# A change to a kernel

A Trainium2 kernel in raw Bass. Each change is traced through the code before it is run; then its result is given, and at the end why.

## The inputs

From the reference program:

~~~python
kernel_name = 'mk_xattn_ffn_d1_seqx_r4_336b1c'
~~~

The reference program's inputs, by name, type and shape:

~~~text
x: float32 [8, 256, 256]
ctx_1024: float32 [8, 256, 256]
L0_xattn_W_q: float32 [256, 256]
L0_xattn_W_k: float32 [256, 256]
L0_xattn_W_v: float32 [256, 256]
L0_xattn_b_v: float32 [256]
L0_xattn_W_o: float32 [256, 256]
L0_xattn_b_o: float32 [256]
L0_ffn_wg: float32 [256, 8]
L0_ffn_w1: float32 [8, 256, 1024]
L0_ffn_b1: float32 [8, 1024]
L0_ffn_w2: float32 [8, 1024, 256]
L0_ffn_b2: float32 [8, 256]
~~~

## The kernel

This version passes the check below. Parts that the changes do not touch are left out, as marked.

~~~python
import struct
from contextlib import ExitStack
import concourse.bass as bass
from concourse import mybir
P = 128
F32 = mybir.dt.float32
F32R = mybir.dt.float32r
BF16 = mybir.dt.bfloat16
I32 = mybir.dt.int32
U32 = mybir.dt.uint32
ALU = mybir.AluOpType
ACT = mybir.ActivationFunctionType
AX_X = mybir.AxisListType.X
HEADS = 16
HD = 16
# ... lines 16 to 21 stand in the diff
MASKED = -1e38
UNITS = 3 * GROUPS
EXPERTS = 8
TOPK = 2
BUFS = 3
# ... lines 27 to 29 left out
def wait_alone(eng, started, semaphore, value):
    if not isinstance(value, int):
        value = eng.to_reg(value)
    eng.wait_ge(started, 1)
    eng.wait_ge(semaphore, value)
def attention(nc, sem, sb, persist, x, ctx_in, Wq, Wk, Wv, bv, Wo, bo, wg, w1, b1, w2, b2, xn_rows, out):
# ... lines 36 to 42 stand in the diff
    max_bank = [ps[:, 0, :], ps[:, 1, :]]
    prob_score = ps[:, 3:6, :].rearrange("p a b -> p (a b)")
    value_bank = ps[:, 7, :]
    bank = [ps[:, 2, :], ps[:, 6, :]]
    first_bank = [ps[:, 3, :], ps[:, 4, :], ps[:, 5, :]]
# ... lines 48 to 75 left out
    Qs = [sb(f"Qs{b}", [P, HEADS, S], BF16) for b in range(BUFS)]
    Ks = [sb(f"Ks{b}", [P, HEADS, S], BF16) for b in range(BUFS)]
    V = [sb(f"V{q}", [P, 2, HEADS, VW], F32) for q in range(2)]
# ... lines 79 to 81 left out
    PT = [sb(f"PT{g}", [P, HPG * (S + P)], F32) for g in range(2)]
    OT = sb("OT", [P, GROUPS, S], F32)
    rec = sb("rec", [P, 2, HEADS], F32)
    attn = sb("attn", [P, 2, HEADS, HD], F32)
    aT_hi = sb("aT_hi", [P, 2, S], F32R)
# ... lines 87 to 92 stand in the diff
    x0_loaded, x1_loaded, x2_loaded, x_loaded = sem("x0_loaded"), sem("x1_loaded"), sem("x2_loaded"), sem("x_loaded")
# ... lines 94 to 96 left out
    const_tmp, const_ready, ones_ready, v_padded = sem("const_tmp"), sem("const_ready"), sem("ones_ready"), sem("v_padded")
# ... lines 98 to 107 left out
    q_zeroed = [sem(f"q_zeroed{b}") for b in range(BUFS)]
    k_filled = [sem(f"k_filled{b}") for b in range(BUFS)]
    a_done, max_done, nm_ready, nmT_done, nmT_ready = (sem(n) for n in ("a_done", "max_done", "nm_ready", "nmT_done", "nmT_ready"))
    b_done, exp_done, mask_done, av_done, ot_ready = (sem(n) for n in ("b_done", "exp_done", "mask_done", "av_done", "ot_ready"))
    ott_done, rec_ready, norm_done = sem("ott_done"), sem("rec_ready"), sem("norm_done")
    at_done, aT_hi_ready, aT_lo_ready, op_done = sem("at_done"), sem("aT_hi_ready"), sem("aT_lo_ready"), sem("op_done")
# ... lines 114 to 119 stand in the diff
    xn_tiles = xn_rows.rearrange("(b t p) m -> b p t m", t=2, p=P)
    def steps(step):
        for s in range(B + 1):
            step(s)
    def proj_part(s):
        return s + 2 < B
    def max_part(s):
        return -1 <= s < B - 1
    def score_part(s):
        return 0 <= s < B
    def out_part(s):
        return s >= 1
    def max_unit(u):
        g, part = divmod(u, 3)
# ... lines 134 to 146 left out
    with block:
# ... lines 148 to 203 left out
        def _(pool):
# ... lines 205 to 215 left out
            def split_rest(rest, part, rest_ready, m_ready, l_ready, stacked, n):
# ... lines 217 to 221 left out
                pool.tensor_tensor(part["l"][:, :, :].rearrange("p a b -> p (a b)"), rest[:, :, :].rearrange("p a b -> p (a b)"),
                                   part["m"][:, :, :].rearrange("p a b -> p (a b)"), ALU.subtract).then_inc(l_ready, 1)
            def mask_constants():
                pool.memset(identb[:, :], 1.0).then_inc(const_tmp, 1)
                pool.memset(mask0[:, :, :], 0.0).then_inc(const_tmp, 1)
                pool.memset(mask1[:, :, :], 0.0).then_inc(const_tmp, 1)
                pool.wait_ge(const_tmp, 4)
                pool.affine_select(identb[:, :], identb[:, :], [[-1, P]], ALU.is_equal, 0.0, base=0, channel_multiplier=1).then_inc(const_ready, 1)
                pool.affine_select(mask1[:, :, :], mask1[:, :, :], [[0, 2], [-1, P]], ALU.is_gt, MASKED, base=0, channel_multiplier=1).then_inc(const_ready, 1)
                pool.affine_select(mask0[:, :, :], mask0[:, :, :], [[0, HPG], [-1, P]], ALU.is_gt, MASKED, base=0, channel_multiplier=1).then_inc(const_tmp, 1)
                pool.wait_ge(const_tmp, 5)
# ... lines 233 to 249 stand in the diff
                pool.tensor_scalar(ve[:, 1, :], mv[:, :, 0], -1.0, None, ALU.mult).then_inc(done, 1)
                wait_alone(pool, started, done, 4 * n + 2)
# ... lines 252 to 257 stand in the diff
                pool.wait_ge(xn_ready, 2 * (n + 1))
                if first(n, 1):
                    pool.wait_ge(small_loaded, 48)
                xs = x_all[:, bass.ds(2 * n, 2), :]
                pool.tensor_tensor(xs, xs, bo_bc[:, :].unsqueeze(1).broadcast_to([P, 2, D]), ALU.add).then_inc(xbo_ready, 1)
# ... lines 263 to 279 left out
            def step(s):
# ... lines 281 to 284 left out
                if score_part(s):
# ... lines 286 to 291 stand in the diff
                    mask(s, 1)
# ... lines 293 to 297 left out
                if s + 3 < B:
# ... lines 299 to 322 left out
        def _(act):
# ... lines 324 to 339 left out
            def normalise(dst, n, mean_scale, done):
                for t in range(2):
                    x_tile = x_all[:, bass.ds(2 * n + t, 1), :].rearrange("p a m -> p (a m)")
                    act.activation(dst[:, t, :], x_tile, ACT.Identity, bias=mean_scale[:, 1, t:t + 1],
                                   scale=mean_scale[:, 0, t:t + 1]).then_inc(done, 1)
# ... lines 345 to 384 left out
            def normalise_x2(s):
                act.wait_ge(ln2_pow, 4 * s)
                act.wait_ge(x2n_stored, 16 * s)
                normalise(x2n, s - 1, rs2, x2n_ready)
# ... lines 389 to 394 stand in the diff
                    act.wait_ge(max_stacked, 16 * (s + 1))
                act.activation(nmT[:, :], bank[1][0:2 * HEADS, 0:S], ACT.Copy).then_inc(nmT_ready, 1)
                wait_alone(act, started, nmT_ready, s + 2)
                act.dma_start(Qs[(s + 1) % BUFS][ROWS:ROWS + 2, :, :], nmT[:, :]).then_inc(max_stacked, 16)
            def step(s):
                if B - 3 < s < B:
# ... lines 401 to 418 left out
                    prefetch(s - (B - 2) + 2)
                else:
                    if proj_part(s) and s > 0:
# ... lines 422 to 427 stand in the diff
                        round_queries(s)
# ... lines 429 to 431 left out
                    elif score_part(s):
# ... lines 433 to 475 left out
        def _(dve):
# ... lines 477 to 516 left out
            def normalise(s, t):
                dve.wait_ge(ott_done, 2 * (s - 1) + t + 1)
                heads = bank[1 - t].rearrange("p (h c) -> p h c", c=VW)
                dve.reciprocal(rec[:, t, :], heads[:, :, HD]).then_inc(rec_ready, 1)
                dve.wait_ge(rec_ready, 2 * (s - 1) + t + 1)
                dve.tensor_tensor(attn[:, t], heads[:, :, 0:HD], rec[:, t, :].unsqueeze(2).broadcast_to([P, HEADS, HD]),
                                  ALU.mult).then_inc(norm_done, 1)
# ... lines 524 to 532 left out
            def add_output(s):
                x2 = x_all[:, bass.ds(2 * (s - 1), 2), :]
                dve.wait_ge(op_done, s)
                dve.wait_ge(xbo_ready, s)
                dve.tensor_tensor(x2, bank[1].rearrange("p (t m) -> p t m", t=2), x2, ALU.add).then_inc(x2_ready, 1)
                wait_alone(dve, started, x2_ready, s)
                norm_stats(x2, st2, mv2, ln2_stats, s - 1)
# ... lines 540 to 549 left out
            def logits(s):
                dve.wait_ge(rt_done, s)
                dve.tensor_copy(lg[:, :, :], bank[0][:, 0:2 * EXPERTS].rearrange("p (t e) -> p t e", t=2)).then_inc(lg_ready, 1)
                top_two(s - 1)
            def split_maxima(s):
                dve.wait_ge(max_done, UNITS * (s + 2))
# ... lines 556 to 558 left out
                dve.wait_ge(nm_ready, 2 * (s + 1) + 1)
# ... lines 560 to 565 stand in the diff
                split_lo(cT_lo, cT_hi, c_sb[s % 2][:, :, :].rearrange("p a b -> p (a b)"), cT_hi_ready, s + 3, cT_lo_ready)
# ... lines 567 to 570 left out
            def split_attention(s):
                split_lo(aT_lo, aT_hi, bank[1], aT_hi_ready, s, aT_lo_ready)
            def step(s):
                if B - 3 < s < B:
# ... lines 575 to 585 left out
                    if out_part(s):
                        add_output(s)
                    if max_part(s):
# ... lines 589 to 591 left out
                        maxima(s, 5)
# ... lines 593 to 598 stand in the diff
                    split_queries(s)
# ... lines 600 to 662 left out
            add_value_bias(0)
# ... lines 664 to 669 stand in the diff
                Q, K = Qs[(s + 1) % BUFS], Ks[(s + 1) % BUFS]
                for u in (2 * pair, 2 * pair + 1):
# ... lines 672 to 676 left out
                    if not (first(s, 0) and u < 2):
                        pe.wait_ge(max_done, UNITS * (s + 1) + u - 1)
# ... lines 679 to 686 left out
            def b_scores(s, g):
# ... lines 688 to 696 left out
                for hh in range(HPG):
                    h = HPG * g + hh
                    last = pe.matmul(prob_score[:, HPG * S + hh * P:HPG * S + (hh + 1) * P], Ks[s % BUFS][:, h, P:S], Qs[s % BUFS][:, h, P:S],
# ... lines 700 to 716 left out
            def turn_values(s, t):
                if t == 0:
                    pe.wait_ge(ot_ready, 2 * s)
                    if not (s > B - 1):
                        pe.wait_ge(nmT_ready, s + 1)
                elif max_part(s):
                    pe.wait_ge(v_ready, s + 2)
                elif not score_part(s):
                    pe.wait_ge(lg_ready, s - 1)
                for g in range(GROUPS):
                    last = pe.transpose(bank[1 - t][:, g * P:(g + 1) * P], OT[:, g, t * P:(t + 1) * P], ident[:, :])
                last.then_inc(ott_done, 1)
# ... lines 729 to 744 left out
            def turn_attention(s):
                pe.wait_ge(norm_done, 2 * s)
                turn(bank[1], lambda t: attn[:, t].rearrange("p h d -> p (h d)"), at_done)
            def turn_x2(s):
                pe.wait_ge(x2n_ready, 2 * s)
                if proj_part(s):
                    pe.wait_ge(q_rest_ready, s + 3)
                turn(bank[1], lambda t: x2n[:, t, :], x2t_done)
# ... lines 753 to 771 left out
            def project(to, n, hi, lo, done):
                for t in range(2):
                    m = 0
                    for k in range(2):
                        for a, w in ((hi, w_hi), (lo, w_hi), (hi, w_lo)):
                            m += 1
                            last = pe.matmul(to[:, t * D:(t + 1) * D], a[:, k, t * P:(t + 1) * P], w[:, n, k, :],
# ... lines 779 to 800 left out
            def outputs(s):
                pe.wait_ge(aT_lo_ready, s)
                if s == 1:
                    pe.wait_ge(w_lo_ready, 4)
                project(bank[1], 3, aT_hi, aT_lo, op_done)
            def router(s):
                pe.wait_ge(x2T_ready, s)
                if first(s, 2):
                    pe.wait_ge(small_loaded, 48)
                if proj_part(s):
                    pe.wait_ge(k_rest_ready, s + 3)
                elif max_part(s):
                    pe.wait_ge(v_ready, s + 2)
                for t in range(2):
                    for k in range(2):
# ... lines 816 to 823 stand in the diff
                    a_scores(s, 1)
# ... lines 825 to 946 left out
def experts(nc, sem, sb, persist, out, w1, b1, w2, b2, xn_rows):
    E, D, C, _ = w1.shape
# ... lines 949 to 975 stand in the diff
    part = sb("part", [P, 3, KT], BF16)
# ... lines 977 to 984 stand in the diff
    w2_lo = [sb(f"w2_lo{q}", [P, C, D], F32R) for q in range(2)]
    Xg = [sb(f"Xg{q}", [P, ST, D], F32) for q in range(2)]
    XT_hi = [sb(f"XT_hi{q}", [P, 2, CAP], F32R) for q in range(2)]
    XT_lo = [sb(f"XT_lo{q}", [P, 2, CAP], F32R) for q in range(2)]
    hr = [sb(f"hr{c}", [P, CAP], F32) for c in range(2)]
    h_hi = [sb(f"h_hi{c}", [P, CAP], F32R) for c in range(4)]
    h_lo = [sb(f"h_lo{c}", [P, CAP], F32R) for c in range(4)]
    Yb = sb("Yb", [P, ST, D], F32)
    Y = [sb(f"Y{q}", [P, ST, D], F32) for q in range(2)]
    counted, placed_a, placed_b, table_done = sem("counted"), sem("placed_a"), sem("placed_b"), sem("table_done")
    placed_k, ratio_ready = sem("placed_k"), sem("ratio_ready")
    gate_parts, in_gate_ready, gate_table_done, slot_gate_ready = (sem(n) for n in ("gate_parts", "in_gate_ready", "gate_table_done", "slot_gate_ready"))
    biased = sem("biased")
    gidx_ready, sidx_ready = sem("gidx_ready"), sem("sidx_ready")
    gathered = [[sem(f"gathered{q}_{j}") for j in range(ST)] for q in range(2)]
    scattered = [sem(f"scattered{q}") for q in range(2)]
    xt_done, xt_hi_ready, xt_lo_ready = sem("xt_done"), sem("xt_hi_ready"), sem("xt_lo_ready")
# ... lines 1002 to 1007 stand in the diff
    last_bank = [ps[:, 5, 0:D], ps[:, 6, 0:D], ps[:, 0, 0:D], ps[:, 1, 0:D]]
    def half_of(small, spare, e, c):
        if e < E - 1 or c < 4:
# ... lines 1011 to 1016 left out
    out_rows = out.rearrange("b s m -> (b s) m")
# ... lines 1018 to 1026 left out
    def static(e, n):
        return isinstance(e, int) and e >= n
    block = nc.Block()
    with block:
        @block.sync
        def _(sp):
            def step(e, q, it):
# ... lines 1034 to 1043 left out
                sp.dma_start(b2_bc[q][:, :], b2[bass.ds(e + 2, 1), :].broadcast_to([P, D])).then_inc(biases_loaded[q], 16)
            steps(step)(sp)
            for q in range(2):
                sp.wait_ge(scattered[q], 16 * ST * (E // 2))
# ... lines 1048 to 1076 stand in the diff
            act.activation(ratio[:, :], dl_all[:, :], ACT.Exp).then_inc(ratio_ready, 1)
            def split_weights(e, q, it):
                act.wait_ge(weights_loaded[q], 32 * (it + 1))
                if not (isinstance(e, int) and e < 2):
                    act.wait_ge(f2_part, C * (e - 1))
                for k in range(2):
                    act.activation(w1_hi[q][:, k], raw1[q][:, k], ACT.Copy).then_inc(wh_ready, 1)
                for k in range(2):
                    act.activation(w2_hi[q][:, 4 * k:4 * k + 4], raw2[q][:, 4 * k:4 * k + 4], ACT.Copy).then_inc(wh_ready, 1)
# ... lines 1086 to 1091 left out
            def step(e, q, it):
                act.wait_ge(biases_loaded[q], 32 * (it + 1))
                for c in range(C):
# ... lines 1095 to 1097 left out
                    elif not (isinstance(e, int) and e < 1):
                        act.wait_ge(hl_ready, C * e + c - 1)
                    act.activation(hr[c % 2][:, :], h_bank[c % 4], ACT.Relu, bias=b1_sb[q][:, c:c + 1]).then_inc(hr_ready, 1)
                    if c == 1 and not static(e, E - 1):
                        split_weights(e + 1, 1 - q, it + q)
# ... lines 1103 to 1109 stand in the diff
        @block.vector
        def _(dve):
            chain = [0]
            def then(ins):
# ... lines 1114 to 1154 stand in the diff
                    dve.tensor_tensor(w1_lo[q][:, n], raw1[q][:, n], w1_hi[q][:, n].bitcast(F32), ALU.subtract).then_inc(wl_ready, 1)
# ... lines 1156 to 1159 left out
            def turn_rows(e, q):
                for k in range(2):
# ... lines 1162 to 1170 stand in the diff
                        dve.wait_ge(f2_part, C * e + c - 3)
# ... lines 1172 to 1174 left out
                    if c % 2 and not static(e, E - 1):
# ... lines 1176 to 1186 stand in the diff
                        dve.tensor_tensor(Yb[:, j, :], last_bank[j], b2_bc[q][:, :], ALU.add).then_inc(biased, 1)
                        wait_alone(dve, started, biased, 2 * e + j + 1)
                        dve.tensor_scalar(Y[q][:, j, :], Yb[:, j, :], slot_gate[:, ST * e + j:ST * e + j + 1], None, ALU.mult).then_inc(y_ready, 1)
                    return
                dve.wait_ge(f2_part, C * (e + 1))
                for n in range(2):
                    dve.tensor_tensor(Yb[:, 2 * n:2 * n + 2, :], y_bank[n].rearrange("p (j m) -> p j m", j=2),
                                      b2_bc[q][:, :].unsqueeze(1).broadcast_to([P, 2, D]), ALU.add).then_inc(biased, 1)
                for j in range(ST):
# ... lines 1196 to 1205 left out
            for n in range(3):
                dve.tensor_copy(part[:, n, :], left).then_inc(gate_parts, 1)
                if n < 2:
                    dve.wait_ge(gate_parts, 2 * n + 1)
                    dve.tensor_tensor(rest[:, n, :], left, part[:, n, :], ALU.subtract).then_inc(gate_parts, 1)
# ... lines 1211 to 1213 left out
            steps(step)(dve)
# ... lines 1215 to 1233 stand in the diff
                    pe.wait_ge(gathered[q][j], 16 * (it + 1))
                    for k in range(2):
                        last = pe.transpose(xt_bank[:, k, j * P:(j + 1) * P], Xg[q][:, j, k * P:(k + 1) * P], ident[:, :])
                last.then_inc(xt_done, 1)
            def step(e, q, it):
                def layer1(c):
                    if c == 0:
                        pe.wait_ge(wl_ready, 4 * (e + 1))
# ... lines 1242 to 1248 stand in the diff
                            pe.wait_ge(xt_lo_ready, 2 * e + k + 1)
                        for w, a in ((w1_hi, XT_hi), (w1_lo, XT_hi), (w1_hi, XT_lo)):
                            n += 1
                            last = pe.matmul(h_bank[c % 4], w[q][:, k, c, :], a[q][:, k, :], start=(n == 1), stop=(n == 6))
                    last.then_inc(h_done, 1)
                def layer2(c):
                    pe.wait_ge(hl_ready, C * e + c + 1)
                    if c == 0 and not (isinstance(e, int) and e < 1):
                        pe.wait_ge(biased, 2 * e)
                    for j in range(ST):
                        for n, (a, w) in enumerate(((h_hi, w2_hi), (h_lo, w2_hi), (h_hi, w2_lo))):
                            last = pe.matmul(y_bank[j // 2][:, (j % 2) * D:(j % 2 + 1) * D], a[c % 4][:, j * P:(j + 1) * P], w[q][:, c, :],
                                             start=(c == 0 and n == 0 and j % 2 == 0), stop=(c == C - 1 and n == 2), skip_group_check=True)
                    last.then_inc(f2_part, 1)
                def last_layer2(j):
                    for c in range(C):
# ... lines 1265 to 1268 left out
                        for n, (a, w) in enumerate(((h_hi_of, w2_hi), (h_lo_of, w2_hi), (h_hi_of, w2_lo))):
                            last = pe.matmul(last_bank[j], a(e, c)[:, j * P:(j + 1) * P], w[q][:, c, :],
# ... lines 1271 to 1281 left out
                for c in range(C):
# ... lines 1283 to 1285 left out
                    if c == C - 4 and isinstance(e, int) and e < 1:
# ... lines 1287 to 1294 stand in the diff
            turn_rows(0, 0, 0)
            steps(step)(pe)
def program(nc, x, ctx_1024, Wq, Wk, Wv, bv, Wo, bo, wg, w1, b1, w2, b2, out):
    B, S, D = x.shape
    T = B * S
    C = w1.shape[2]
    KT = TOPK * T // P
    with ExitStack() as ctx:
        def sem(name):
            return ctx.enter_context(nc.semaphore(name))
        def sb(name, shape, dt):
            return ctx.enter_context(nc.sbuf_tensor(name, shape, dt))
        xn_rows = nc.dram_tensor("xn_rows", [T, D], F32, kind="Internal").ap()
        persist = {
            "x_all": sb("x_all", [P, T // P, D], F32),
            "ident": sb("ident", [P, P], F32),
            "dl_all": sb("dl_all", [P, T // P], F32),
# ... lines 1312 to 1318 stand in the diff
            "iota_k": sb("iota_k", [P, KT], F32),
            "iota_p": sb("iota_p", [P, 1], F32),
# ... lines 1321 to 1324 left out
            "ps": ctx.enter_context(nc.psum_tensor("ps", [P, 8, 512], F32)),
# ... lines 1326 to 1329 left out
        for part, args in ((attention, (x, ctx_1024, Wq, Wk, Wv, bv, Wo, bo, wg, w1, b1, w2, b2, xn_rows, out)),
                           (experts, (out, w1, b1, w2, b2, xn_rows))):
            with ExitStack() as own:
                part(nc, sem, lambda n, s, d: own.enter_context(nc.sbuf_tensor(n, s, d)), persist, *args)
# ... lines 1334 to 1345 left out
def kernel(**inputs):
# ... lines 1347 to 1352 left out
    for name in _INS:
        a = _np.ascontiguousarray(lay_out(name, _np.asarray(inputs[name])))
        arrays[f"in_{name}_dram"] = a
        args.append(nc.dram_tensor(f"in_{name}_dram", a.shape, _mybir.dt.from_np(a.dtype), kind="ExternalInput").ap())
# ... lines 1357 to 1360 left out
~~~

## The check

Each version is built for the chip and then run in the instruction-level simulator with its race detector on. The run must end, and the outputs must be finite and agree with the reference within bounds. A version can fail by a data race, a semaphore race, a deadlock, NaN or inf, wrong values, a read of memory that it has not written, or a refusal by the build. The simulator fills memory that was never written with NaN and refuses most reads of bytes that still belong to an earlier tile.

## Change 1, to the kernel above

~~~diff
--- before.py
+++ after.py
@@ -16,6 +16,7 @@
 HPG = 4
 GROUPS = HEADS // HPG
 VW = 32
+CAP = 512
 PARTS = P // HD
 ROWS = P - 2
 EPS = 1e-5
@@ -36,7 +37,7 @@
     B, S, D = x.shape
     x_all, ident, dl_all, expert_all, ps = (persist[k] for k in ("x_all", "ident", "dl_all", "expert_all", "ps"))
     raw1, raw2, b1_sb, b2_bc = (persist[k] for k in ("raw1", "raw2", "b1_sb", "b2_bc"))
-    tri, onesb, carry = (persist[k] for k in ("tri", "onesb", "carry"))
+    tri, onesb, in_slot, eq = (persist[k] for k in ("tri", "onesb", "in_slot", "eq"))
     iota_e, iota_s, iota_g, iota_k, iota_p = (persist[k] for k in ("iota_e", "iota_s", "iota_g", "iota_k", "iota_p"))
     started = persist["started"]
     weights_loaded, biases_loaded = persist["weights_loaded"], persist["biases_loaded"]
@@ -87,6 +88,17 @@
     aT_lo = sb("aT_lo", [P, 2, S], F32R)
     x2n = sb("x2n", [P, 2, D], F32)
     x2T = sb("x2T", [P, 2, S], F32)
+    TILES = 2 * B
+    EARLY = TILES - 2
+    SLOTS = TOPK * TILES
+    carry = sb("carry", [P, EXPERTS, TOPK, EARLY], F32)
+    onehot = sb("onehot", [P, EXPERTS, TOPK, EARLY], BF16)
+    up_to = sb("up_to", [P, EXPERTS, TOPK, EARLY], BF16)
+    base = sb("base", [P, EXPERTS, TOPK, EARLY], F32)
+    pos = sb("pos", [P, TOPK, EARLY], F32)
+    c3 = sb("c3", [P, TOPK, EARLY], F32)
+    spart = sb("spart", [P, TOPK, EARLY], BF16)
+    grp = sb("grp", [P, TOPK, EARLY], BF16)
     lg = sb("lg", [P, 2, EXPERTS], F32)
     top8 = sb("top8", [P, 2, 8], F32)
     idx8 = sb("idx8", [P, 2, 8], U32)
@@ -114,6 +126,12 @@
     x2_ready, ln2_stats, ln2_pow, x2n_ready, x2n_stored = (sem(n) for n in ("x2_ready", "ln2_stats", "ln2_pow", "x2n_ready", "x2n_stored"))
     x2t_done, x2T_ready, rt_done, lg_ready, top_ready, top_used = (sem(n) for n in ("x2t_done", "x2T_ready", "rt_done", "lg_ready", "top_ready", "top_used"))
     x2_stored = sem("x2_stored")
+    chained, onehot_ready, counted, eq_ready, in_slot_ready, in_tile_ready, early_done = (
+        sem(n) for n in ("early_chained", "early_onehot", "early_counted", "early_eq", "early_in_slot", "early_in_tile", "early_done"))
+    free = Qs[(B - 3) % BUFS][:, :, :].rearrange("p h t -> p (h t)")
+    in_tile = [free[:, n * TOPK * EARLY * SLOTS:(n + 1) * TOPK * EARLY * SLOTS].rearrange("p (k t g) -> p k t g", k=TOPK, g=SLOTS) for n in range(2)]
+    early_count = ps[:, 0, 0:EXPERTS * TOPK * EARLY].rearrange("p (n t) -> p n t", t=EARLY)
+    late_count = ps[:, 0, EXPERTS * TOPK * EARLY:EXPERTS * TOPK * TILES].rearrange("p (n t) -> p n t", t=2)
     x_tiles = x.rearrange("b (t p) m -> p (b t) m", p=P)
     ctx_tiles = ctx_in.rearrange("b (k p) t -> b p k t", p=P)
     out_tiles = out.rearrange("b (t p) m -> b p t m", p=P)
@@ -233,17 +251,17 @@
                 pool.memset(mask0[0:1, :, 0:1], 0.0).then_inc(const_ready, 1)
             def routing_constants():
                 exact = dict(allow_small_or_imprecise_dtypes=True)
-                pool.memset(tri[:, :], -1.0).then_inc(const_tmp, 1)
+                pool.memset(tri[:, :], 1.0).then_inc(const_tmp, 1)
                 pool.memset(onesb[:, :], 1.0).then_inc(const_tmp, 1)
-                pool.memset(carry[:, :, :], 1.0).then_inc(const_tmp, 1)
+                pool.memset(carry[:, :, :, :], 1.0).then_inc(const_tmp, 1)
                 pool.iota(iota_e[:, :], [[1, EXPERTS]], base=0, channel_multiplier=0, **exact).then_inc(const_tmp, 1)
                 pool.iota(iota_s[:, :], [[1, P]], base=0, channel_multiplier=0, **exact).then_inc(const_tmp, 1)
                 pool.iota(iota_g[:, :], [[1, iota_g.shape[1]]], base=0, channel_multiplier=0, **exact).then_inc(const_tmp, 1)
-                pool.iota(iota_k[:, :], [[1, iota_k.shape[1]]], base=1, channel_multiplier=0, **exact).then_inc(const_tmp, 1)
+                pool.iota(iota_k[:, :], [[0, TOPK], [P, TILES]], base=P, channel_multiplier=0, **exact).then_inc(const_tmp, 1)
                 pool.iota(iota_p[:, :], [[1, 1]], base=0, channel_multiplier=1, **exact).then_inc(const_tmp, 1)
                 pool.wait_ge(const_tmp, 8)
-                pool.affine_select(tri[:, :], tri[:, :], [[-1, P]], ALU.is_ge, 0.0, base=0, channel_multiplier=1).then_inc(const_tmp, 1)
-                pool.memset(carry[:, :, 0:1], 0.0).then_inc(const_tmp, 1)
+                pool.affine_select(tri[:, :], tri[:, :], [[1, P]], ALU.is_gt, 0.0, base=0, channel_multiplier=-1).then_inc(const_tmp, 1)
+                pool.memset(carry[:, :, :, 0:1], 0.0).then_inc(const_tmp, 1)
             def powers(n, stats, mv, ve, rs, done):
                 wait_alone(pool, started, stats, 4 * n + 4)
                 pool.tensor_scalar(ve[:, 0, :], mv[:, :, 1], EPS, None, ALU.add).then_inc(done, 1)
@@ -252,6 +270,10 @@
                 pool.tensor_tensor(rs[:, 0, :], ve[:, 0, :], half[:, :], ALU.pow).then_inc(done, 1)
                 wait_alone(pool, started, done, 4 * n + 3)
                 pool.tensor_tensor(rs[:, 1, :], ve[:, 1, :], rs[:, 0, :], ALU.mult).then_inc(done, 1)
+            def early_tiles():
+                pool.wait_ge(eq_ready, 1)
+                tiles = iota_k[:, :].rearrange("p (k t) -> p k t", k=TOPK)[:, :, 0:EARLY].unsqueeze(3).broadcast_to([P, TOPK, EARLY, SLOTS])
+                pool.tensor_tensor(in_tile[1], eq[:, :, 0:EARLY, :], tiles, ALU.mult).then_inc(in_tile_ready, 1)
             def norm_powers(n):
                 powers(n, ln1_stats, mv1[n % 2], ve1[n % 2], rs1[n % 2], ln1_pow)
             def add_bias(n):
@@ -286,6 +308,8 @@
                     mask(s, 0)
                 if B - 3 < s < B:
                     mask(s, 1)
+                if s == B:
+                    early_tiles()
                 if out_part(s):
                     powers(s - 1, ln2_stats, mv2, ve2, rs2, ln2_pow)
                 if score_part(s) and not B - 3 < s < B:
@@ -389,6 +413,10 @@
             def copy_x2(s):
                 act.wait_ge(x2t_done, s)
                 round_bank(x2T, bank[1]).then_inc(x2T_ready, 1)
+            def early_rows():
+                act.wait_ge(eq_ready, 1)
+                for k in range(TOPK):
+                    act.activation(in_tile[0][:, k], eq[:, k, 0:EARLY, :], ACT.Copy, scale=iota_p[:, 0:1]).then_inc(in_tile_ready, 1)
             def copy_maxima(s):
                 act.wait_ge(nmT_done, s + 2)
                 if not first(s, 0):
@@ -422,6 +450,8 @@
                         round_context(s)
                     if out_part(s):
                         round_attention(s)
+                    if s == B:
+                        early_rows()
                     if proj_part(s) and s > 0:
                         round_x(s)
                     if s == 0:
@@ -560,6 +590,36 @@
                 dve.tensor_tensor(nm_s[:, :, 1, :], nm[:, :, :], nm_s[:, :, 0, :], ALU.subtract).then_inc(nm_ready, 1)
             def split_x(s):
                 split_lo(xT_lo, xT_hi, bank[0], xT_hi_ready, s + 3, xT_lo_ready)
+            chain = [0]
+            def then(ins):
+                chain[0] += 1
+                ins.then_inc(chained, 1)
+                dve.wait_ge(chained, chain[0])
+            def early_onehot():
+                dve.wait_ge(top_used, 3 * (B - 1))
+                dve.tensor_tensor(onehot[:, :, :, :], expert_all[:, :, 0:EARLY].unsqueeze(1).broadcast_to([P, EXPERTS, TOPK, EARLY]),
+                                  iota_e[:, :].unsqueeze(2).unsqueeze(3).broadcast_to([P, EXPERTS, TOPK, EARLY]), ALU.is_equal).then_inc(onehot_ready, 1)
+                dve.wait_ge(onehot_ready, 1)
+                dve.tensor_tensor_scan(up_to[:, :, :, :].rearrange("p e k t -> p (e k t)"), carry[:, :, :, :].rearrange("p e k t -> p (e k t)"),
+                                       onehot[:, :, :, :].rearrange("p e k t -> p (e k t)"), 0.0, ALU.mult, ALU.add).then_inc(onehot_ready, 1)
+            def early_positions():
+                dve.wait_ge(counted, 1)
+                then(dve.tensor_tensor(base[:, :, :, :].rearrange("p e k t -> p (e k t)"), early_count.rearrange("p n t -> p (n t)"),
+                                       onehot[:, :, :, :].rearrange("p e k t -> p (e k t)"), ALU.mult))
+                then(dve.tensor_reduce(pos[:, :, :].rearrange("p k t -> p (k t)"), base[:, :, :, :].rearrange("p e k t -> p (k t) e"), AX_X, ALU.add))
+                then(dve.tensor_scalar(pos[:, 1, :], pos[:, 1, :], -1.0, float(CAP - 1), ALU.mult, ALU.add))
+                then(dve.tensor_scalar(c3[:, :, :], pos[:, :, :], float(P), None, ALU.is_ge))
+                for n in range(2, CAP // P):
+                    then(dve.scalar_tensor_tensor(c3[:, :, :], pos[:, :, :], float(n * P), c3[:, :, :], ALU.is_ge, ALU.add))
+            def early_groups():
+                then(dve.scalar_tensor_tensor(spart[:, :, :], c3[:, :, :], -float(P), pos[:, :, :], ALU.mult, ALU.add))
+                then(dve.scalar_tensor_tensor(grp[:, :, :], expert_all[:, :, 0:EARLY], float(CAP // P), c3[:, :, :], ALU.mult, ALU.add))
+                dve.tensor_tensor(eq[:, :, 0:EARLY, :], grp[:, :, :].unsqueeze(3).broadcast_to([P, TOPK, EARLY, SLOTS]),
+                                  iota_g[:, :].unsqueeze(1).unsqueeze(1).broadcast_to([P, TOPK, EARLY, SLOTS]), ALU.is_equal).then_inc(eq_ready, 1)
+            def early_slots(k, n):
+                cols = slice(n * EARLY // 2, (n + 1) * EARLY // 2)
+                dve.tensor_tensor(in_slot[:, k, cols, :], spart[:, k, cols].unsqueeze(2).broadcast_to([P, EARLY // 2, P]),
+                                  iota_s[:, :].unsqueeze(1).broadcast_to([P, EARLY // 2, P]), ALU.is_equal).then_inc(in_slot_ready, 1)
             def split_context(s):
                 if s > -2:
                     dve.wait_ge(v_done, s + 2)
@@ -593,6 +653,19 @@
                         split_maxima(s)
                     if out_part(s):
                         logits(s)
+                elif s == B:
+                    early_onehot()
+                    normalise(s, 0)
+                    normalise(s, 1)
+                    early_positions()
+                    split_attention(s)
+                    early_groups()
+                    early_slots(0, 0)
+                    add_output(s)
+                    early_slots(0, 1)
+                    early_slots(1, 0)
+                    early_slots(1, 1)
+                    logits(s)
                 elif s == 0:
                     maxima(s, 0)
                     maxima(s, 1)
@@ -664,6 +737,7 @@
             split_x(0)
             steps(step)
             dve.wait_ge(top_used, 3 * B)
+            dve.wait_ge(early_done, 1)
         @block.tensor
         def _(pe):
             def a_scores(s, pair):
@@ -816,8 +890,41 @@
                         last = pe.matmul(bank[0][:, t * EXPERTS:(t + 1) * EXPERTS], x2T[:, k, t * P:(t + 1) * P],
                                          wg_sb[:, k, :], start=(k == 0), stop=(k == 1))
                 last.then_inc(rt_done, 1)
+            def early_counts():
+                pe.wait_ge(onehot_ready, 1)
+                pe.wait_ge(max_done, UNITS * B)
+                oh = onehot[:, :, :, :].rearrange("p e k t -> p (e k) t")
+                sums = up_to[:, :, :, :].rearrange("p e k t -> p (e k) t")
+                pe.matmul(early_count, tri[:, :], oh, start=True, stop=True, skip_group_check=True)
+                pe.wait_ge(onehot_ready, 2)
+                pe.matmul(early_count[:, :, 1:EARLY], onesb[:, :], sums[:, :, 0:EARLY - 1], start=False, stop=True, skip_group_check=True)
+                for t in range(2):
+                    last = pe.matmul(late_count[:, :, t], onesb[:, :], sums[:, :, EARLY - 1], start=False, stop=True, skip_group_check=True)
+                last.then_inc(counted, 1)
+            def early_table(k, n):
+                if k == 0 and n == 0:
+                    pe.wait_ge(in_tile_ready, 3)
+                pe.wait_ge(in_slot_ready, 2 * k + n + 1)
+                for t in range(n * EARLY // 2, (n + 1) * EARLY // 2):
+                    for which in range(2):
+                        last = pe.matmul(ps[:, 1, k * SLOTS:(k + 1) * SLOTS], in_slot[:, k, t, :], in_tile[which][:, k, t, :],
+                                         start=(k == 0 and t == 0 and which == 0), stop=True, skip_group_check=True)
+                if k == 1 and n == 1:
+                    last.then_inc(early_done, 1)
             def step(s):
-                if s == 0:
+                if s == B:
+                    turn_values(s, 0)
+                    turn_values(s, 1)
+                    early_counts()
+                    turn_attention(s)
+                    outputs(s)
+                    early_table(0, 0)
+                    early_table(0, 1)
+                    turn_x2(s)
+                    router(s)
+                    early_table(1, 0)
+                    early_table(1, 1)
+                elif s == 0:
                     a_scores(s, 0)
                     queries(s)
                     b_scores(s, 0)
@@ -949,27 +1056,26 @@
     T = xn_rows.shape[0]
     TILES = T // P
     KT = TOPK * TILES
-    CAP = TOPK * T // E
+    EARLY = TILES - 2
+    assert CAP == TOPK * T // E
     ST = CAP // P
     SLOTS = E * ST
     ident, dl_all, expert_all, ps = (persist[k] for k in ("ident", "dl_all", "expert_all", "ps"))
     raw1, raw2, b1_sb, b2_bc = (persist[k] for k in ("raw1", "raw2", "b1_sb", "b2_bc"))
-    tri, onesb, carry = (persist[k] for k in ("tri", "onesb", "carry"))
+    tri, onesb, in_slot, eq = (persist[k] for k in ("tri", "onesb", "in_slot", "eq"))
     iota_e, iota_s, iota_g, iota_k, iota_p = (persist[k] for k in ("iota_e", "iota_s", "iota_g", "iota_k", "iota_p"))
     weights_loaded, biases_loaded, started = (persist[k] for k in ("weights_loaded", "biases_loaded", "started"))
-    onehot = sb("onehot", [P, E, KT], BF16)
-    base = sb("base", [P, E, KT], F32)
-    pos = sb("pos", [P, KT], F32)
-    c3 = sb("c3", [P, KT], F32)
-    spart = sb("spart", [P, KT], BF16)
-    grp = sb("grp", [P, KT], BF16)
-    in_slot = sb("in_slot", [P, KT, P], BF16)
-    in_tile = sb("in_tile", [P, KT, 2, SLOTS], BF16)
-    eq = sb("eq", [P, KT, SLOTS], BF16)
+    onehot = sb("late_onehot", [P, E, TOPK, 2], BF16)
+    base = sb("late_base", [P, E, TOPK, 2], F32)
+    pos = sb("late_pos", [P, TOPK, 2], F32)
+    c3 = sb("late_c3", [P, TOPK, 2], F32)
+    spart = sb("late_spart", [P, TOPK, 2], BF16)
+    grp = sb("late_grp", [P, TOPK, 2], BF16)
+    in_tile = [sb(f"late_in_tile{n}", [P, TOPK, 2, SLOTS], BF16) for n in range(2)]
+    empty = sb("empty", [P, SLOTS], F32)
+    second = sb("second", [P, SLOTS], F32)
     row = sb("row", [P, SLOTS], F32)
     adj = sb("adj", [P, SLOTS], F32)
-    from_row = sb("from_row", [P, SLOTS], F32)
-    to_row = sb("to_row", [P, SLOTS], F32)
     ratio = sb("ratio", [P, TILES], F32)
     den = sb("den", [P, TILES], F32)
     gates = sb("gates", [P, TOPK, TILES], F32)
@@ -977,8 +1083,10 @@
     rest = sb("rest", [P, 2, KT], F32)
     in_gate = sb("in_gate", [P, KT, 3, SLOTS], BF16)
     slot_gate = sb("slot_gate", [P, SLOTS], F32)
-    gather_idx = [sb(f"gather_idx{q}", [P, ST], I32) for q in range(2)]
-    scatter_idx = [sb(f"scatter_idx{q}", [P, ST], I32) for q in range(2)]
+    gather_idx = sb("gather_idx", [P, SLOTS], I32)
+    scatter_idx = sb("scatter_idx", [P, SLOTS], I32)
+    gate_sum = sb("gate_sum", [P, TOPK, SLOTS], F32)
+    gate_two = sb("gate_two", [P, SLOTS], F32)
     w1_hi = [sb(f"w1_hi{q}", [P, 2, C, P], F32R) for q in range(2)]
     w1_lo = [sb(f"w1_lo{q}", [P, 2, C, P], F32R) for q in range(2)]
     w2_hi = [sb(f"w2_hi{q}", [P, C, D], F32R) for q in range(2)]
@@ -1002,6 +1110,7 @@
     wh_ready, wl_ready = sem("wh_ready"), sem("wl_ready")
     h_done, hr_ready, hh_ready, hl_ready = sem("h_done"), sem("hr_ready"), sem("hh_ready"), sem("hl_ready")
     f2_part, last_y_done, y_ready = sem("f2_part"), sem("last_y_done"), sem("y_ready")
+    late_count = ps[:, 0, E * TOPK * EARLY:E * TOPK * TILES].rearrange("p (n t) -> p n t", t=2)
     xt_bank = ps[:, 0:2, :]
     h_bank = [ps[:, 2, :], ps[:, 3, :], ps[:, 4, :], ps[:, 7, :]]
     y_bank = [ps[:, 5, :], ps[:, 6, :]]
@@ -1048,29 +1157,30 @@
         @block.gpsimd
         def _(pool):
             def gather(e, q):
-                wait_alone(pool, started, gidx_ready, e + 1)
+                wait_alone(pool, started, gidx_ready, 1)
                 if not (isinstance(e, int) and e < 2):
                     wait_alone(pool, started, xt_done, e - 1)
                 for j in range(ST):
                     pool.indirect_dma_start(Xg[q][:, j, :], None, xn_rows[:, :],
-                                            bass.IndirectOffsetOnAxis(ap=gather_idx[q][:, j:j + 1], axis=0)).then_inc(gathered[q][j], 16)
+                                            bass.IndirectOffsetOnAxis(ap=gather_idx[:, ST * e + j:ST * e + j + 1], axis=0)).then_inc(gathered[q][j], 16)
             def step(e, q, it):
                 if not static(e, E - 2):
                     gather(e + 2, q)
-                pool.wait_ge(sidx_ready, e + 1)
+                pool.wait_ge(sidx_ready, 1)
                 if not (isinstance(e, int) and e < 1):
                     wait_alone(pool, started, scattered[1 - q], 16 * ST * (it + q))
                 for j in range(ST):
                     wait_alone(pool, started, y_ready, ST * e + j + 1)
-                    pool.indirect_dma_start(out_rows[:, :], bass.IndirectOffsetOnAxis(ap=scatter_idx[q][:, j:j + 1], axis=0),
+                    pool.indirect_dma_start(out_rows[:, :], bass.IndirectOffsetOnAxis(ap=scatter_idx[:, ST * e + j:ST * e + j + 1], axis=0),
                                             Y[q][:, j, :], None, bounds_check=T - 1, oob_is_err=False, compute_op=ALU.add).then_inc(scattered[q], 16)
             pool.wait_ge(placed_b, 1)
-            pool.tensor_tensor(in_tile[:, :, 1, :], eq[:, :, :], iota_k[:, :].unsqueeze(2).broadcast_to([P, KT, SLOTS]), ALU.mult).then_inc(placed_k, 1)
+            tiles = iota_k[:, :].rearrange("p (k t) -> p k t", k=TOPK)[:, :, EARLY:].unsqueeze(3).broadcast_to([P, TOPK, 2, SLOTS])
+            pool.tensor_tensor(in_tile[1][:, :, :, :], eq[:, :, EARLY:, :], tiles, ALU.mult).then_inc(placed_k, 1)
             gather(0, 0)
             gather(1, 1)
             pool.wait_ge(gate_parts, 5)
             for n in range(3):
-                pool.tensor_tensor(in_gate[:, :, n, :], eq[:, :, :], part[:, n, :].unsqueeze(2).broadcast_to([P, KT, SLOTS]), ALU.mult).then_inc(in_gate_ready, 1)
+                pool.tensor_tensor(in_gate[:, :, n, :], eq[:, :, :, :].rearrange("p k t g -> p (k t) g"), part[:, n, :].unsqueeze(2).broadcast_to([P, KT, SLOTS]), ALU.mult).then_inc(in_gate_ready, 1)
             steps(step)(pool)
         @block.scalar
         def _(act):
@@ -1103,7 +1213,8 @@
                 if not static(e, E - 1):
                     turn_rows(e + 1, 1 - q)
             act.wait_ge(placed_b, 1)
-            act.activation(in_tile[:, :, 0, :], eq[:, :, :], ACT.Copy, scale=iota_p[:, 0:1]).then_inc(placed_k, 1)
+            act.activation(in_tile[0][:, :, :, :].rearrange("p k t g -> p k (t g)"), eq[:, :, EARLY:, :].rearrange("p k t g -> p k (t g)"),
+                           ACT.Copy, scale=iota_p[:, 0:1]).then_inc(placed_k, 1)
             split_weights(0, 0, 0)
             turn_rows(0, 0)
             steps(step)(act)
@@ -1114,41 +1225,31 @@
                 chain[0] += 1
                 ins.then_inc(placed_a, 1)
                 dve.wait_ge(placed_a, chain[0])
-            queue = expert_all[:, :, :].rearrange("p k t -> p (k t)")
-            then(dve.tensor_tensor(onehot[:, :, :], queue.unsqueeze(1).broadcast_to([P, E, KT]),
-                                   iota_e[:, :].unsqueeze(2).broadcast_to([P, E, KT]), ALU.is_equal))
+            queue = expert_all[:, :, EARLY:]
+            then(dve.tensor_tensor(onehot[:, :, :, :], queue.unsqueeze(1).broadcast_to([P, E, TOPK, 2]),
+                                   iota_e[:, :].unsqueeze(2).unsqueeze(3).broadcast_to([P, E, TOPK, 2]), ALU.is_equal))
             dve.wait_ge(counted, 1)
-            not_before = ps[:, 0, 0:E * KT]
-            total = ps[:, 0, E * KT:2 * E * KT]
-            flat = base[:, :, :].rearrange("p e n -> p (e n)")
-            then(dve.tensor_tensor_scan(flat, carry[:, :, :].rearrange("p e n -> p (e n)"), total, 0.0, ALU.mult, ALU.add))
-            then(dve.tensor_tensor(flat, flat, not_before, ALU.add))
-            then(dve.tensor_tensor(flat, flat, onehot[:, :, :].rearrange("p e n -> p (e n)"), ALU.mult))
-            then(dve.tensor_reduce(pos[:, :], base[:, :, :].rearrange("p e n -> p n e"), AX_X, ALU.add))
-            then(dve.tensor_scalar(c3[:, :], pos[:, :], float(P), None, ALU.is_ge))
+            then(dve.tensor_tensor(base[:, :, :, :].rearrange("p e k t -> p (e k t)"), late_count.rearrange("p n t -> p (n t)"),
+                                   onehot[:, :, :, :].rearrange("p e k t -> p (e k t)"), ALU.mult))
+            then(dve.tensor_reduce(pos[:, :, :].rearrange("p k t -> p (k t)"), base[:, :, :, :].rearrange("p e k t -> p (k t) e"), AX_X, ALU.add))
+            then(dve.tensor_scalar(pos[:, 1, :], pos[:, 1, :], -1.0, float(CAP - 1), ALU.mult, ALU.add))
+            then(dve.tensor_scalar(c3[:, :, :], pos[:, :, :], float(P), None, ALU.is_ge))
             for n in range(2, ST):
-                then(dve.scalar_tensor_tensor(c3[:, :], pos[:, :], float(n * P), c3[:, :], ALU.is_ge, ALU.add))
-            then(dve.scalar_tensor_tensor(spart[:, :], c3[:, :], -float(P), pos[:, :], ALU.mult, ALU.add))
-            then(dve.scalar_tensor_tensor(grp[:, :], queue, float(ST), c3[:, :], ALU.mult, ALU.add))
-            dve.tensor_tensor(eq[:, :, :], grp[:, :].unsqueeze(2).broadcast_to([P, KT, SLOTS]),
-                              iota_g[:, :].unsqueeze(1).broadcast_to([P, KT, SLOTS]), ALU.is_equal).then_inc(placed_b, 1)
-            for n in range(KT // 8):
-                dve.tensor_tensor(in_slot[:, 8 * n:8 * n + 8, :], spart[:, 8 * n:8 * n + 8].unsqueeze(2).broadcast_to([P, 8, P]),
-                                  iota_s[:, :].unsqueeze(1).broadcast_to([P, 8, P]), ALU.is_equal).then_inc(placed_b, 1)
+                then(dve.scalar_tensor_tensor(c3[:, :, :], pos[:, :, :], float(n * P), c3[:, :, :], ALU.is_ge, ALU.add))
+            then(dve.scalar_tensor_tensor(grp[:, :, :], queue, float(ST), c3[:, :, :], ALU.mult, ALU.add))
+            dve.tensor_tensor(eq[:, :, EARLY:, :], grp[:, :, :].unsqueeze(3).broadcast_to([P, TOPK, 2, SLOTS]),
+                              iota_g[:, :].unsqueeze(1).unsqueeze(1).broadcast_to([P, TOPK, 2, SLOTS]), ALU.is_equal).then_inc(placed_b, 1)
+            then(dve.scalar_tensor_tensor(spart[:, :, :], c3[:, :, :], -float(P), pos[:, :, :], ALU.mult, ALU.add))
+            dve.tensor_tensor(in_slot[:, :, EARLY:, :], spart[:, :, :].unsqueeze(3).broadcast_to([P, TOPK, 2, P]),
+                              iota_s[:, :].unsqueeze(1).unsqueeze(1).broadcast_to([P, TOPK, 2, P]), ALU.is_equal).then_inc(placed_b, 1)
             dve.wait_ge(table_done, 1)
-            then(dve.tensor_scalar(row[:, :], ps[:, 1, SLOTS:2 * SLOTS], float(P), -float(P), ALU.mult, ALU.add))
-            then(dve.tensor_tensor(row[:, :], row[:, :], ps[:, 1, 0:SLOTS], ALU.add))
-            then(dve.tensor_scalar(adj[:, :], row[:, :], float(T), -float(T), ALU.is_ge, ALU.mult))
-            then(dve.tensor_tensor(row[:, :], row[:, :], adj[:, :], ALU.add))
-            then(dve.tensor_scalar(from_row[:, :], row[:, :], 0.0, None, ALU.max))
-            dve.tensor_copy(gather_idx[0][:, :], from_row[:, 0:ST]).then_inc(gidx_ready, 1)
-            dve.tensor_copy(gather_idx[1][:, :], from_row[:, ST:2 * ST]).then_inc(gidx_ready, 1)
-            then(dve.tensor_scalar(adj[:, :], row[:, :], 0.0, 1e6, ALU.is_lt, ALU.mult))
-            then(dve.tensor_tensor(to_row[:, :], row[:, :], adj[:, :], ALU.add))
-            def scatter_rows(e, q, it):
-                if not (isinstance(e, int) and e < 2):
-                    dve.wait_ge(scattered[q], 16 * ST * it)
-                dve.tensor_copy(scatter_idx[q][:, :], to_row[:, bass.ds(ST * e, ST)]).then_inc(sidx_ready, 1)
+            first_table, second_table = ps[:, 1, 0:SLOTS], ps[:, 1, SLOTS:2 * SLOTS]
+            then(dve.tensor_scalar(empty[:, :], first_table, 0.0, None, ALU.is_equal))
+            then(dve.tensor_tensor(second[:, :], empty[:, :], second_table, ALU.mult))
+            then(dve.tensor_tensor(row[:, :], second[:, :], first_table, ALU.add))
+            dve.tensor_scalar(gather_idx[:, :], row[:, :], -float(P), 0.0, ALU.add, ALU.max).then_inc(gidx_ready, 1)
+            then(dve.tensor_scalar(adj[:, :], row[:, :], 0.0, 1e6, ALU.is_equal, ALU.mult))
+            dve.scalar_tensor_tensor(scatter_idx[:, :], row[:, :], -float(P), adj[:, :], ALU.add, ALU.add).then_inc(sidx_ready, 1)
             def weights_part(e, q, n):
                 dve.wait_ge(wh_ready, 4 * e + n + 1)
                 if n < 2:
@@ -1162,9 +1263,6 @@
                     dve.wait_ge(xt_hi_ready, 2 * e + k + 1)
                     dve.tensor_tensor(XT_lo[q][:, k, :], xt_bank[:, k, :], XT_hi[q][:, k, :].bitcast(F32), ALU.subtract).then_inc(xt_lo_ready, 1)
             def step(e, q, it):
-                if not static(e, E - 2):
-                    dve.wait_ge(xt_done, e + 1)
-                    dve.tensor_copy(gather_idx[q][:, :], from_row[:, bass.ds(ST * (e + 2), ST)]).then_inc(gidx_ready, 1)
                 for c in range(C):
                     dve.wait_ge(hr_ready, C * e + c + 1)
                     if not (e < 1 and c < 4) and not (e == E - 1 and c >= 4):
@@ -1176,11 +1274,18 @@
                         weights_part(e + 1, 1 - q, c // 2)
                     if isinstance(e, int) and e < 1 and c == C - 1:
                         dve.wait_ge(gate_table_done, 1)
-                        dve.tensor_reduce(slot_gate[:, :], h_bank[0][:, 0:3 * SLOTS].rearrange("p (a g) -> p g a", a=3), AX_X, ALU.add).then_inc(slot_gate_ready, 1)
-                        dve.wait_ge(slot_gate_ready, 1)
+                        for k in range(TOPK):
+                            dve.tensor_reduce(gate_sum[:, k, :], h_bank[0][:, k * 3 * SLOTS:(k + 1) * 3 * SLOTS].rearrange("p (a g) -> p g a", a=3),
+                                              AX_X, ALU.add).then_inc(slot_gate_ready, 1)
+                        dve.wait_ge(slot_gate_ready, 2)
+                        dve.tensor_tensor(gate_two[:, :], empty[:, :], gate_sum[:, 1, :], ALU.mult).then_inc(slot_gate_ready, 1)
+                        dve.wait_ge(slot_gate_ready, 3)
+                        dve.tensor_tensor(slot_gate[:, :], gate_two[:, :], gate_sum[:, 0, :], ALU.add).then_inc(slot_gate_ready, 1)
+                        dve.wait_ge(slot_gate_ready, 4)
                 if not static(e, E - 1):
                     turn_rows(e + 1, 1 - q)
-                scatter_rows(e, q, it)
+                if not (isinstance(e, int) and e < 2):
+                    dve.wait_ge(scattered[q], 16 * ST * it)
                 if e == E - 1:
                     for j in range(ST):
                         dve.wait_ge(last_y_done, j + 1)
@@ -1215,19 +1320,20 @@
         @block.tensor
         def _(pe):
             pe.wait_ge(placed_a, 1)
-            oh = onehot[:, :, :].rearrange("p e n -> p (e n)")
-            pe.matmul(ps[:, 0, 0:E * KT], tri[:, :], oh, start=True, stop=True)
-            pe.matmul(ps[:, 0, E * KT:2 * E * KT], onesb[:, :], oh, start=True, stop=True).then_inc(counted, 1)
+            oh = onehot[:, :, :, :].rearrange("p e k t -> p (e k) t")
+            pe.matmul(late_count, tri[:, :], oh, start=False, stop=True, skip_group_check=True)
+            pe.matmul(late_count[:, :, 1], onesb[:, :], oh[:, :, 0], start=False, stop=True, skip_group_check=True).then_inc(counted, 1)
             pe.wait_ge(placed_k, 2)
-            for n in range(KT):
-                if n % 8 == 0:
-                    pe.wait_ge(placed_b, n // 8 + 2)
-                last = pe.matmul(ps[:, 1, 0:2 * SLOTS], in_slot[:, n, :], in_tile[:, n].rearrange("p a g -> p (a g)"),
-                                 start=(n == 0), stop=(n == KT - 1))
+            pe.wait_ge(placed_b, 2)
+            for k in range(TOPK):
+                for t in range(2):
+                    for which in range(2):
+                        last = pe.matmul(ps[:, 1, k * SLOTS:(k + 1) * SLOTS], in_slot[:, k, EARLY + t, :], in_tile[which][:, k, t, :],
+                                         start=False, stop=True, skip_group_check=True)
             last.then_inc(table_done, 1)
             def turn_rows(e, q, it):
                 if isinstance(e, int) and e < 1:
-                    pe.wait_ge(gidx_ready, 2)
+                    pe.wait_ge(gidx_ready, 1)
                 else:
                     pe.wait_ge(xt_lo_ready, 2 * e)
                 for j in range(ST):
@@ -1242,7 +1348,7 @@
                     if not (isinstance(e, int) and e < 1 and c < 4):
                         pe.wait_ge(hr_ready, C * e + c - 3)
                     if isinstance(e, int) and e == 1 and c == 0:
-                        pe.wait_ge(slot_gate_ready, 1)
+                        pe.wait_ge(slot_gate_ready, 2)
                     n = 0
                     for k in range(2):
                         if c == 0:
@@ -1287,8 +1393,9 @@
                         pe.wait_ge(in_gate_ready, 3)
                         pe.wait_ge(hr_ready, 5)
                         for n in range(KT):
-                            last = pe.matmul(h_bank[0][:, 0:3 * SLOTS], in_slot[:, n, :], in_gate[:, n].rearrange("p a g -> p (a g)"),
-                                             start=(n == 0), stop=(n == KT - 1))
+                            k, t = divmod(n, TILES)
+                            last = pe.matmul(h_bank[0][:, k * 3 * SLOTS:(k + 1) * 3 * SLOTS], in_slot[:, k, t, :], in_gate[:, n].rearrange("p a g -> p (a g)"),
+                                             start=(n == 0), stop=True, skip_group_check=True)
                         last.then_inc(gate_table_done, 1)
                     if c == C - 4 and not static(e, E - 1):
                         turn_rows(e + 1, 1 - q, it + q)
@@ -1312,7 +1419,8 @@
             "expert_all": sb("expert_all", [P, TOPK, T // P], F32),
             "tri": sb("tri", [P, P], BF16),
             "onesb": sb("onesb", [P, P], BF16),
-            "carry": sb("carry", [P, EXPERTS, KT], F32),
+            "in_slot": sb("in_slot", [P, TOPK, T // P, P], BF16),
+            "eq": sb("eq", [P, TOPK, T // P, TOPK * T // P], BF16),
             "iota_e": sb("iota_e", [P, EXPERTS], F32),
             "iota_s": sb("iota_s", [P, P], BF16),
             "iota_g": sb("iota_g", [P, TOPK * T // P], BF16),
~~~

### Trace

1. The hunks in order.
 - Constants: `CAP = 512` becomes global.
 - Attention set-up: `in_slot` and `eq` come from persist. New SBUF `carry`, `onehot`, `up_to`, `base`, `pos`, `c3`, `spart`, `grp`; seven semaphores; `in_tile` laid over `Qs[(B - 3) % BUFS]`; `early_count` and `late_count` in bank 0.
 - Pool constants: sign and direction of `tri`, pattern of `iota_k`, shape of `carry`.
 - Pool `early_tiles` and ACT `early_rows` fill `in_tile`.
 - DVE: one-hot, scan, positions, groups, slots, and a separate `s == B` branch.
 - PE: `early_counts` in bank 0, `early_table` in bank 1, and a separate `s == B` branch.
 - Experts: only two tiles placed there; one gather index and one scatter index for all experts; table and gates split by k, merged through `empty`.
 - Persist: `carry` out, `in_slot` and `eq` in.

2. Sizes. `assert CAP == TOPK * T // E` with E = 8 gives T = 2048. Hence TILES = 16, B = 8, KT = 32, ST = 4, SLOTS = 32, EARLY = 14. `early_count` is columns 0:224 and `late_count` 224:256 of bank 0. Both tables take columns 0:64 of bank 1. The gate table takes 192 columns of `h_bank[0]`. All stay inside a 512-column bank.

3. Prefix count. `tri` keeps 1 where -p + j > 0, so `lhsT.T @ rhs` counts strictly earlier rows. The scan has carry 0 at each t = 0 and 1 elsewhere, so `up_to` restarts for every (e, k). Tile 5 receives tri × one-hot 5 plus ones × `up_to[4]`. Tile 13 receives `up_to[12]`. Late tiles 14 and 15 receive `sums[:, :, 13]`, later tri × their one-hots, and tile 15 also ones × one-hot 14. Per-partition counts reach at most 14, exact in bf16. The count closes.

4. Are the `start=False` writes to `late_count` reading NaN? The first matmul has `start=True`; per the Trainium skill's page "PSUM — Partial Sum Buffer" this clears the bits over the whole 2 KiB bank, and a later matmul overwrites where the bit is clear. Columns 224:256 are thus overwritten once at t = 0 and once at t = 1, in disjoint columns, and the expert phase adds to them. Bank 1 works alike: k = 0, t = 0, which = 0 clears, and the k = 1 columns 32:64 are overwritten by their first write, then added to. In the gate table n = 0 clears and n = 16 overwrites columns 96:192.

5. Do banks 0 and 1 have other users then? Both are `max_bank`. `split_maxima` waits `UNITS * (s + 2)`, whose last value is 12·8; PE waits `max_done, UNITS * B` before the first write. Attention's other banks are 2 to 7. In experts, `xt_bank` overwrites banks 0 and 1, but PE `turn_rows(0, 0, 0)` waits `gidx_ready`. That increment follows `row`, which has read both tables, each read closed by `then`. The count bank was read before `table_done` could come. No collision.

6. Meaning of the slots. Previously all first choices preceded second choices. Now k = 1 uses `CAP - 1 - pos`. A second choice j was kept when n1 + j < 512, which is exactly slot 511 - j ≥ n1, a slot no first choice took. Where both land, `empty` is 0 and the second entry is dropped, in the table and in `gate_two`. First-choice overflow gives `spart` ≥ 128 and second-choice overflow gives a negative `spart`; neither matches 0..127, bf16 rounding included.

7. Table values. `iota_k` is 128·(t + 1), up to 2048; `iota_p` goes up to 127. Both are exact in bf16. An occupied slot has at least 128, so zero means empty. Gather takes max(row - 128, 0). Scatter takes row - 128 when occupied, or 999872 when empty, beyond `bounds_check=T - 1`. The `iota_k` pattern has 2·16 elements, as many as the flat output's 32.

8. Is the `Qs` overlay free? (8 - 3) % 3 = 2. Batch 5 was its last owner; batches 6 and 7 use buffers 0 and 1. Each half has 896 elements, 1792 of 4096. ACT and Pool write after `eq_ready`, which follows `counted` from PE, later in PE's order than the batch 5 scores. The Trainium skill's "TensorE: Matmul & The Clock Gate" has matmuls completing in program order, so those reads are over.

9. Is `expert_all` ready for tiles 0:14? Batch 6 holds tiles 12 and 13; `top_used` 3·7 = 21 covers it. The place where `top_used` is incremented is left out, and so is the call of `routing_constants`, so whether those constants precede step B in time is not shown here.

10. Waits at step B.
 - DVE: one-hot, normalise, `counted`, `split_attention`, `eq_ready`, slots (0, 0), `add_output`, three more slots, logits.
 - PE: turns, counts (`onehot_ready` 1 and 2), attention turn, outputs, tables.
 - ACT: `round_attention` stands before `early_rows`, so `split_attention` is fed before ACT waits on `eq_ready`.
 - Pool: `early_tiles` waits on `eq_ready`, which DVE gives before needing `xbo_ready` 8 or `ln2_pow`.
 - PE's `early_table(0, 1)` needs `in_slot_ready` 2, after `add_output`, whose `op_done` PE has already given.
 - `in_tile_ready` reaches 2 + 1 = 3. `early_table(1, 1)` needs `in_slot_ready` 4, given before DVE waits for `rt_done`.
 No cycle appears in the printed lines.

11. DVE hazards. The scan waits for `onehot_ready` 1. Position and group operations pass through `then`; `eq` and the slots read `grp` and `spart` after their waits. In experts, `spart` is computed after `eq` but waited on before `in_slot`. `placed_b` reaches 2, which PE waits for. `slot_gate_ready` goes 1 to 4; PE waits 2, which are exactly the two reads of `h_bank[0]`.

12. Removed waits. Gather and scatter indices are no longer overwritten, so the old `xt_done` guard on DVE has nothing left to protect. The guard `scattered[q]` for `Y[q]` is kept, for e ≥ 2 at 16·ST·it.

13. Operand legality. Every DVE operation has at most one PSUM input. Pool and ACT touch only SBUF in the new lines. `eq[:, :, 0:EARLY, :]` has three free dims as written, within a three-dim pattern. Matmul operands are bf16 on both sides. The scan writes small integers in bf16; no page forbids it. Index slices such as `ST * e + j` need an integer e, and `if e == E - 1` and `e < 1 and c < 4` treat it as one; the `steps` body is left out.

14. Space. Persist grows by 8192 + 2048 - 1024 = 9216 bytes per partition, attention by another 3024. The total cannot be formed from the printed lines. Experts lose `in_slot`, the large `in_tile` and `eq`, so they shrink.

15. Weighing. No printed line leads to a failure. The riskiest new access is the late accumulation onto bank 0 and bank 1 across the phase boundary, closed by the single `start=True` per bank and by `max_done, UNITS * B`. What remains is in unseen lines: the place of the `top_used` increments and of `routing_constants`, SBUF and semaphore room, and builder checks on the scan and iota. The forecast is a pass.

Verdict before the run: it passes the check (chance of passing: 75 in 100).

### Result

The version passed the check. It also gave the right result on a Trainium2 chip.

## Why change 1 passed

A near version failed with a data race:

~~~text
PsumBankConflict: PSUM bank conflict (core 0): DVE READ(ps) and the earlier PE WRITE(ps) both use PSUM bank 0, partitions 0-31, and nothing orders them: the earlier instruction is PE instruction #1436 and engine DVE is only synchronized with PE instructions through #1434.
Prior Instruction I-3625 :  PE Matmult out=[dt.float32@ps_set+225:[[4096, 128], [2, 16]]] in=[dt.bfloat16@up_to_set+13:[[224, 128], [14, 16]], dt.bfloat16@onesb_set:[[128, 128], [1, 128]]] start_tensor_calc=False stop_tensor_calc=True tile_size=(128, 128) tile_position=(0, 0) 
[cut]
~~~

From that version to this one:

~~~diff
--- before.py
+++ after.py
@@ -898,7 +898,8 @@
                 pe.matmul(early_count, tri[:, :], oh, start=True, stop=True, skip_group_check=True)
                 pe.wait_ge(onehot_ready, 2)
-                pe.matmul(early_count[:, :, 1:EARLY], onesb[:, :], sums[:, :, 0:EARLY - 1], start=False, stop=True, skip_group_check=True).then_inc(counted, 1)
+                pe.matmul(early_count[:, :, 1:EARLY], onesb[:, :], sums[:, :, 0:EARLY - 1], start=False, stop=True, skip_group_check=True)
                 for t in range(2):
-                    pe.matmul(late_count[:, :, t], onesb[:, :], sums[:, :, EARLY - 1], start=False, stop=True, skip_group_check=True)
+                    last = pe.matmul(late_count[:, :, t], onesb[:, :], sums[:, :, EARLY - 1], start=False, stop=True, skip_group_check=True)
+                last.then_inc(counted, 1)
             def early_table(k, n):
                 if k == 0 and n == 0:
~~~

The riskiest access is DVE's first read of bank 0 in `early_positions`, after `dve.wait_ge(counted, 1)`. PE writes that bank four times in `early_counts`: the `tri` product, the `onesb` product into columns 1:EARLY, and two `late_count` products. DVE reads only `early_count`, columns 0:224, but `late_count` is columns 224:256 of the same 2 KiB bank.

The near version put `.then_inc(counted, 1)` on the second matmul, so two bank 0 writes still followed it. The message names `ps_set+225` with step 2 and count 16: `late_count[:, :, 1]`, fed by `up_to_set+13`. DVE was synchronized only through #1434, and this write is #1436.

This version has `last.then_inc(counted, 1)` on the second `late_count` matmul. Matmuls complete in program order, so one increment covers all four. The later `early_table` products go to bank 1.

The deciding rule is that two engines must be ordered by bank and quadrant, not by address. It comes from the skill page on PSUM, and the message applies it. On the chip the page has such an overlap raise `PSUM_COLLISION`, and colliding readers mostly get wrong data. The near version on the chip: not run.

The trace in hindsight. The forecast was right. Steps 4 and 5 carried most of it: one `start=True` per bank, and `max_done` at 96 before bank 0 is reused. Step 5's "No collision" looked at earlier and later users of banks 0 and 1, but never at which matmul carries `counted`; steps 8 and 10 used `counted` only for buffer reuse and for cycles. The one place the near version broke was therefore never tested. The recounts agree: 224 and 32 columns, 896 elements per half, 999872, 9216 and 3024 bytes. Steps 9, 13 and 14 left open `top_used`, `routing_constants`, the integer e in `steps`, the scan's low precision and the space; the pass settles these for this build and these inputs.

To carry over. When matmuls are added to a PSUM bank that another engine reads after one semaphore, check that the increment sits on the last matmul writing that bank before the read, or on a later matmul, even if the added ones use columns the reader never touches.
